# Reordering of row gathers and accumulating row stores in the GpSimd tile loop of the expert phase

A Trainium2 kernel in raw Bass, reviewed for correctness before it was run.

## The reference

~~~python
import numpy as np
import jax
import jax.numpy as jnp
def _softmax(x, axis=-1):
    return jax.nn.softmax(x, axis=axis)
def _gelu(x):
    return jax.nn.gelu(x, approximate=True)
def _silu(x):
    return jax.nn.silu(x)
def _sigmoid(x):
    return jax.nn.sigmoid(x)
def _layernorm(x, axis=-1, eps=1e-05):
    m = jnp.mean(x, axis=axis, keepdims=True)
    v = jnp.var(x, axis=axis, keepdims=True)
    return (x - m) / jnp.sqrt(v + eps)
def _scatter_add(tgt, idx, src, axis=0):
    return tgt.at[idx].add(src)
def _segment_sum(src, seg, n):
    return jax.ops.segment_sum(src, seg, n)
kernel_name = 'mk_xattn_ffn_d1_seqx_r4_df0ea3'
def setup_inputs(seed: int=0):
    np.random.seed(seed)
    _w = jnp.asarray
    def _rec_inputs():
        import jax
        import jax.numpy as jnp
        _rk = jax.random.key(seed)
        x = 7.22e-05 + 1 * jax.random.normal(jax.random.fold_in(_rk, 1), (2, 1024, 256), jnp.float32)
        _lenS = 1024 - jax.random.randint(jax.random.fold_in(_rk, 7), (2,), 0, max(1, 1024 // 4) + 1, jnp.int32)
        _lenS2 = 64 - jax.random.randint(jax.random.fold_in(_rk, 8), (2,), 0, max(1, 64 // 4) + 1, jnp.int32)
        _ctx_1024P = jax.random.normal(jax.random.fold_in(_rk, 11), (2, 16, 256), jnp.float32)
        _ctx_1024c = jax.random.dirichlet(jax.random.fold_in(_rk, 511), 0.3 * jnp.ones((16,), jnp.float32), (2, 64))
        _ctx_1024t = jnp.einsum('bsk,bkd->bsd', _ctx_1024c, _ctx_1024P)
        _ctx_1024t = _ctx_1024t * jax.lax.rsqrt(jnp.mean(jnp.square(_ctx_1024t)) + 1e-12) * 0.953939
        ctx_1024 = 4.13588e-05 + 0.999923 * (_ctx_1024t + 0.3 * jax.random.normal(jax.random.fold_in(_rk, 611), (2, 64, 256), jnp.float32))
        _validS = jnp.arange(1024)[None, :] < _lenS[:, None]
        _validS2 = jnp.arange(64)[None, :] < _lenS2[:, None]
        _causal = jnp.tril(jnp.ones((1024, 1024), dtype=bool))
        mask_SxS2_bk0 = jnp.logical_not(jnp.broadcast_to(_validS2[0:1, :], (1024, 64)))
        return (x, ctx_1024, mask_SxS2_bk0)
    x, ctx_1024, mask_SxS2_bk0 = _rec_inputs()
    def _L0_xattn_setup():
        import jax, jax.numpy as jnp
        import numpy as np
        B, T, D, H = (4, 512, 256, 16)
        DH = D // H
        key = jax.random.key(seed)
        ks = jax.random.split(key, 8)
        scale = 1.0 / np.sqrt(D)
        return {'q': jax.random.normal(ks[0], (B, T, D), dtype=jnp.float32), 'k': jax.random.normal(ks[1], (B, T, D), dtype=jnp.float32), 'v': jax.random.normal(ks[2], (B, T, D), dtype=jnp.float32), 'wq': jax.random.normal(ks[3], (D, D), dtype=jnp.float32) * scale, 'wk': jax.random.normal(ks[4], (D, D), dtype=jnp.float32) * scale, 'wv': jax.random.normal(ks[5], (D, D), dtype=jnp.float32) * scale, 'wo': jax.random.normal(ks[6], (D, D), dtype=jnp.float32) * scale, 'mask': jnp.tril(jnp.ones((T, T), dtype=bool))}
    _L0_xattn_all = _L0_xattn_setup()
    _L0_xattn_in = {k: v for k, v in _L0_xattn_all.items() if k in ('wq', 'wk', 'wv', 'wo')}
    del _L0_xattn_all
    def _L0_ffn_setup():
        import jax, jax.numpy as jnp
        import numpy as np
        TOP_K = 2
        key = jax.random.key(seed)
        k0, k1, k2, k3, k4 = jax.random.split(key, 5)
        B, S, H, I, E = (4, 512, 256, 704, 8)
        s_h = 1.0 / np.sqrt(H)
        s_i = 1.0 / np.sqrt(I)
        return {'x': jax.random.normal(k0, (B, S, H), jnp.float32), 'w_router': jax.random.normal(k1, (E, H), jnp.float32) * s_h, 'w_gate': jax.random.normal(k2, (E, I, H), jnp.float32) * s_h, 'w_up': jax.random.normal(k3, (E, I, H), jnp.float32) * s_h, 'w_down': jax.random.normal(k4, (E, H, I), jnp.float32) * s_i}
    _L0_ffn_all = _L0_ffn_setup()
    _L0_ffn_in = {k: v for k, v in _L0_ffn_all.items() if k in ('w_router', 'w_gate', 'w_up', 'w_down')}
    del _L0_ffn_all
    return {'x': x, 'ctx_1024': ctx_1024, 'mask_SxS2_bk0': mask_SxS2_bk0, 'L0_xattn_wq': _L0_xattn_in['wq'], 'L0_xattn_wk': _L0_xattn_in['wk'], 'L0_xattn_wv': _L0_xattn_in['wv'], 'L0_xattn_wo': _L0_xattn_in['wo'], 'L0_ffn_w_router': _L0_ffn_in['w_router'], 'L0_ffn_w_gate': _L0_ffn_in['w_gate'], 'L0_ffn_w_up': _L0_ffn_in['w_up'], 'L0_ffn_w_down': _L0_ffn_in['w_down']}
def reference(x, ctx_1024, mask_SxS2_bk0, L0_xattn_wq, L0_xattn_wk, L0_xattn_wv, L0_xattn_wo, L0_ffn_w_router, L0_ffn_w_gate, L0_ffn_w_up, L0_ffn_w_down):
    import jax
    import jax.numpy as jnp
    def _L0_xattn_ref(q, k, v, wq, wk, wv, wo, mask):
        import jax, jax.numpy as jnp
        import numpy as np
        B, T, D, H = (4, 512, 256, 16)
        DH = D // H
        Bq, Tq, C = q.shape
        Tk = k.shape[1]
        qh = (q @ wq.T).reshape(Bq, Tq, H, DH).transpose(0, 2, 1, 3)
        kh = (k @ wk.T).reshape(Bq, Tk, H, DH).transpose(0, 2, 1, 3)
        vh = (v @ wv.T).reshape(Bq, Tk, H, DH).transpose(0, 2, 1, 3)
        att = jnp.einsum('bhqd,bhkd->bhqk', qh, kh) / np.sqrt(DH)
        att = jnp.where(mask[None, None, :, :], att, -jnp.inf)
        att = jax.nn.softmax(att, axis=-1)
        out = jnp.einsum('bhqk,bhkd->bhqd', att, vh)
        out = out.transpose(0, 2, 1, 3).reshape(Bq, Tq, C)
        return out @ wo.T
    def _L0_ffn_ref(x, w_router, w_gate, w_up, w_down):
        import jax, jax.numpy as jnp
        import numpy as np
        TOP_K = 2
        B, S, H = x.shape
        E = w_router.shape[0]
        xf = x.reshape(-1, H)
        logits = jnp.einsum('th,eh->te', xf, w_router)
        probs = jax.nn.softmax(logits, axis=-1)
        topw, topi = jax.lax.top_k(probs, TOP_K)
        topw = topw / jnp.sum(topw, axis=-1, keepdims=True)
        onehot = (topi[..., None] == jnp.arange(E)).astype(x.dtype)
        combine = jnp.einsum('tk,tke->te', topw, onehot)
        gate = jax.nn.silu(jnp.einsum('th,eih->eti', xf, w_gate))
        up = jnp.einsum('th,eih->eti', xf, w_up)
        down = jnp.einsum('eti,ehi->eth', gate * up, w_down)
        out = jnp.einsum('eth,te->th', down, combine)
        return out.reshape(B, S, H)
    x = x + _L0_xattn_ref(_layernorm(x, axis=-1), ctx_1024, ctx_1024, L0_xattn_wq, L0_xattn_wk, L0_xattn_wv, L0_xattn_wo, mask_SxS2_bk0)
    x = x + _L0_ffn_ref(_layernorm(x, axis=-1), L0_ffn_w_router, L0_ffn_w_gate, L0_ffn_w_up, L0_ffn_w_down)
    return x
_drawn_inputs = setup_inputs
def setup_inputs(seed=0):
    import zlib
    import numpy as np
    out = dict(_drawn_inputs(seed))
    spreads = {}
    factors = {}
    for name, (base, spread) in spreads.items():
        noise = np.random.default_rng([zlib.crc32(name.encode()), seed]).standard_normal(out[name].shape)
        drawn = base * np.exp(spread * noise) if base else spread * noise
        out[name] = jnp.asarray(drawn.astype(out[name].dtype))
    for name, factor in factors.items():
        out[name] = (out[name] * factor).astype(out[name].dtype)
    return out
~~~

## The kernel before

This version passed the check below.

Parts that the change does not touch are left out, as marked.

~~~python
from contextlib import ExitStack
import concourse.bass as bass
from concourse import mybir
F32 = mybir.dt.float32
F16 = mybir.dt.float16
BF16 = mybir.dt.bfloat16
I32 = mybir.dt.int32
U32 = mybir.dt.uint32
U8 = mybir.dt.uint8
ALU = mybir.AluOpType
ACT = mybir.ActivationFunctionType
AX = mybir.AxisListType
P = 128
B, T, D = 2, 1024, 256
S2, H = 64, 16
DH = D // H
E, I = 8, 704
N = B * T
KC = D // P
NT = N // P
GT = 4
G = NT // GT
GB = G // B
GW = GT * P
HC = H // KC
PAIRS = H // 2
TOPK = 2
TILES = TOPK * N // P + E - 1
IC = -(-I // P)
IL = I - (IC - 1) * P
CW = I // 2
EPS = 1e-5
NEWTON_STEPS = 2 + 3 * 4
ZSCALE = 256.0
HALF_RANGE = 8192.0
LOOPS = (TILES - 3) // 2
M_STEP, PAY_STEP, MEM_STEP = 13, 48, 62
FIRST = 1
CONST_A, CONST_B = 7, 15
LO_UNIT = 4096.0
def block_kernel(nc, x, ctx_t, mask, wq, wk, wv, wo, w_router, w_gu, w_dn, w_dn_last, out):
    ctx = ExitStack()
    with ctx:
        def sb(name, shape, dt=F32):
            return ctx.enter_context(nc.sbuf_tensor(name, shape, dt))
        def sem(name):
            return ctx.enter_context(nc.semaphore(name))
        z_rows = nc.dram_tensor("z_rows", [N, D], F32, kind="Internal").ap()
# ... lines 49 to 71 left out
        used = [0]
        def cut(words, region=None):
            at = used[0]
            used[0] += words
# ... lines 76 to 86 left out
        NI = TOPK * NT
        TC = TILES + 1
# ... lines 89 to 137 left out
        psum = ctx.enter_context(nc.psum_tensor("psum", [P, 8, 512], F32))
# ... lines 139 to 183 left out
        l_prod = sem("l_prod")
        l_ready = sem("l_ready")
        wsq_ready = sem("wsq_ready")
        wsq_whole = sem("wsq_whole")
        scale_link = sem("scale_link")
        scale_ready = sem("scale_ready")
        hi_done = sem("hi_done")
        lo_done = sem("lo_done")
        route = sem("route")
        dexp = sem("dexp")
        counts = sem("counts")
        map_prod = sem("map_prod")
        idx_ready = sem("idx_ready")
        g_moved = sem("g_moved")
        s_moved = sem("s_moved")
        gathered = [sem(f"gathered{i}") for i in range(2)]
        added = [sem(f"added{i}") for i in range(2)]
        tz_prod = sem("tz_prod")
        zhi_ready = sem("zhi_ready")
        zlo_ready = sem("zlo_ready")
        gu_prod = sem("gu_prod")
        gate_ready = sem("gate_ready")
        hid_ready = sem("hid_ready")
        th_prod = sem("th_prod")
        hta_ready = sem("hta_ready")
        htb_ready = sem("htb_ready")
        y_prod = sem("y_prod")
        y_ready = sem("y_ready")
        small_used = [0]
        names = {}
        def rt(name, shape=(NI,)):
            words = 1
            for s in shape:
                words *= s
            if name not in names:
                rows = -(-words // NI)
                names[name] = (small_used[0], rows)
                small_used[0] += rows
                assert small_used[0] <= 40
            at, rows = names[name]
            v = small[:, at:at + rows].rearrange("p a n -> p (a n)")[:, 0:words]
            if len(shape) == 2:
                v = v.rearrange("p (a b) -> p a b", a=shape[0])
            if len(shape) == 3:
                v = v.rearrange("p (a b c) -> p a b c", a=shape[0], b=shape[1])
            return v
        block = ctx.enter_context(nc.Block())
        @block.sync
        def _(sp):
            for s in (hid_ready, gate_ready):
                sp.sem_inc(s, FIRST)
            sp.dma_start(wk_s, wk).then_inc(ld["kv"], 16)
            sp.dma_start(ctx_s, ctx_t).then_inc(ld["kv"], 16)
            sp.dma_start(wv_s, wv).then_inc(ld["kv"], 16)
            x_v = x.rearrange("(g j p) d -> g p j d", j=GT, p=P)
            out_v = out.rearrange("(g j p) d -> g p j d", j=GT, p=P)
            z_v = z_rows.rearrange("(g j p) d -> g p j d", j=GT, p=P)
            sp.dma_start(x_s[:, 0], x_v[0]).then_inc(x_loaded[0], 16)
            sp.dma_start(wq_s[:], wq).then_inc(ld["wq"], 16)
            sp.dma_start(mask_s[:], mask).then_inc(ld["mask"], 16)
            sp.dma_start(x_s[:, 1], x_v[1]).then_inc(x_loaded[1], 16)
            sp.dma_start(wo_s[:], wo).then_inc(ld["wo"], 16)
            sp.dma_start(wr_s[:], w_router).then_inc(ld["wr"], 16)
            for e in range(4):
                sp.dma_start(gu_raw(e), w_gu[e]).then_inc(raw_loaded[e], 16)
            for g in range(2, G):
                sp.dma_start(x_s[:, g], x_v[g]).then_inc(x_loaded[g], 16)
            for e in range(4, E):
                sp.dma_start(gu_raw(e), w_gu[e]).then_inc(raw_loaded[e], 16)
            for g in range(G):
                sp.wait_ge(x1_ready, (g + 1) * GT)
                sp.dma_start(out_v[g], x_s[:, g]).then_inc(x1_stored, 16)
                sp.wait_ge(z_ready, (g + 1) * GT)
                sp.dma_start(z_v[g], z_s[:]).then_inc(z_stored[g % 2], 16)
            sp.wait_ge(l_ready, NT)
            sp.dma_start(dn, w_dn).then_inc(dn_loaded, 16)
            sp.dma_start(dn_last, w_dn_last).then_inc(dn_loaded, 16)
        @block.gpsimd
        def _(pool):
            made = [0]
            def const(ins):
                made[0] += 1
                ins.then_inc(const_done, 1)
                pool.wait_ge(const_done, made[0])
            const(pool.memset(ident[:], 0.0))
            const(pool.affine_select(out=ident[:], in_=ident[:], compare_op=ALU.not_equal, fill=1.0, base=0,
                                     pattern=[[-1, P]], channel_multiplier=1))
            const(pool.tensor_copy(ident16[:], ident[:]))
            const(pool.memset(head_of_row[:], DH ** -0.5))
            const(pool.affine_select(out=head_of_row[:], in_=head_of_row[:], compare_op=ALU.is_ge, fill=0.0,
                                     base=0, pattern=[[-DH, HC]], channel_multiplier=1))
            const(pool.affine_select(out=head_of_row[:], in_=head_of_row[:], compare_op=ALU.is_ge, fill=0.0,
                                     base=DH - 1, pattern=[[DH, HC]], channel_multiplier=-1))
            const(pool.memset(v_pad[:], 0.0))
            assert made[0] == CONST_A
            const(pool.memset(before[:], 1.0))
            const(pool.affine_select(out=before[:], in_=before[:], compare_op=ALU.is_gt, fill=0.0, base=0,
                                     pattern=[[1, P]], channel_multiplier=-1))
            const(pool.memset(ones16[:], 1.0))
            const(pool.iota(iota_i[:], pattern=[[1, P]], base=0, channel_multiplier=0))
            const(pool.tensor_copy(iota_f[:], iota_i[:]))
            const(pool.iota(tok1_i[:], pattern=[[P, NT]], base=1, channel_multiplier=1))
            const(pool.tensor_copy(tok1[:], tok1_i[:]))
            const(pool.tensor_scalar(first_key[:], iota_f[:, 0:E], -1.0, float(E), ALU.mult, ALU.add))
            assert made[0] == CONST_B
            def rescale(g, which, src, dst, ready):
                link, base = nt_link[which], g * NEWTON_STEPS
                var, root, tmp = (newton[:, which, i] for i in range(3))
                def step(ins):
                    nonlocal base
                    base += 1
                    ins.then_inc(link, 1)
                    pool.wait_ge(link, base)
                pool.wait_ge(mv_ready[which], (g + 1) * GT)
                step(pool.tensor_scalar(var, mv[:, which, :, 1], EPS, None, ALU.add))
                step(pool.tensor_scalar(root.bitcast(I32), var.bitcast(I32), -0.5, float(0x5F3759DF),
                                        ALU.mult, ALU.add))
                for i in range(3):
                    step(pool.tensor_tensor(tmp, root, root, ALU.mult))
                    step(pool.tensor_tensor(tmp, tmp, var, ALU.mult))
                    step(pool.tensor_scalar(tmp, tmp, -0.5, 1.5, ALU.mult, ALU.add))
                    step(pool.tensor_tensor(root, root, tmp, ALU.mult))
                for j in range(GT):
                    pool.tensor_scalar(dst[:, j], src[:, j], mv[:, which, j, 0:1], root[:, j:j + 1],
                                       ALU.subtract, ALU.mult).then_inc(ready, 1)
            def norm_x(g):
                if g:
                    pool.wait_ge(x_turned, g * GT)
                rescale(g, 0, x_s[:, g], xn, xn_ready)
            def norm_z(g):
                if g:
                    pool.wait_ge(zt_prod, g * GT)
                    pool.wait_ge(z_stored[(g - 1) % 2], 16 * ((g + 1) // 2))
                rescale(g, 1, x_s[:, g], z_s, z_ready)
            def widen(g):
                for j in range(GT):
                    pool.wait_ge(rinv_ready, g * GT + j + 1)
                    if g and j == 0:
                        pool.wait_ge(o_prod, g * KC)
                    pool.tensor_copy(rinv_w[:, j], rinv[:, j].unsqueeze(2).broadcast_to([P, H, DH]))\
                        .then_inc(rinv_wide, 1)
            def scales(g):
                pool.wait_ge(wsq_ready, 2 * g + 2)
                pool.partition_all_reduce(wsq_all[:], wsq[:], P, bass.bass_isa.ReduceOp.add)\
                    .then_inc(wsq_whole, 1)
                pool.wait_ge(wsq_whole, g + 1)
                base = g * 6
                s2, we = wsq_all[:], wexp[:, 2 * g:2 * g + 2]
                def step(ins):
                    nonlocal base
                    base += 1
                    ins.then_inc(scale_link, 1)
                    pool.wait_ge(scale_link, base)
                step(pool.tensor_scalar(s2, s2, 2.0 ** -100, None, ALU.max))
                k = s2.bitcast(I32)
                step(pool.tensor_scalar(k, k, 2.0 ** -24, 63.5, ALU.mult, ALU.add))
                step(pool.tensor_scalar(we.bitcast(I32), k, 2.0 ** 23, None, ALU.mult))
                step(pool.tensor_scalar(k, k, -2.0 ** 23, 254 * 2.0 ** 23, ALU.mult, ALU.add))
                step(pool.tensor_scalar(winv[:, 2 * g:2 * g + 2], we, 1.0 / (HALF_RANGE * ZSCALE), None,
                                        ALU.mult))
                step(pool.tensor_scalar(wscale[:, 2 * g:2 * g + 2], s2, HALF_RANGE, None, ALU.mult))
                pool.sem_inc(scale_ready, 1)
            norm_x(0)
            for g in range(G):
                if g < G - 1:
                    norm_x(g + 1)
                if g:
                    norm_z(g - 1)
                scales(g)
                widen(g)
            norm_z(G - 1)
            pool.wait_ge(idx_ready, 1)
            pool.wait_ge(x1_stored, 16 * G)
            for i in range(2):
                pool.wait_ge(z_stored[i], 16 * (G // 2))
            def gather(t, s):
                pool.tensor_copy(g_cur[:, s:s + 1], g_idx[:, bass.ds(t, 1)]).then_inc(g_moved, 1)
                pool.wait_ge(g_moved, t + 1)
                pool.sem_inc(waited, 1)
                pool.indirect_dma_start(
                    out=z_in[:, s], out_offset=None, in_=z_rows,
                    in_offset=bass.IndirectOffsetOnAxis(ap=g_cur[:, s:s + 1], axis=0),
                    bounds_check=N - 1, oob_is_err=False).then_inc(gathered[s], 16)
            def add_rows(t, s, own, other):
                if own is not None:
                    pool.wait_ge(added[s], 16 * own)
                pool.tensor_copy(s_cur[:, s:s + 1], s_idx[:, bass.ds(t, 1)]).then_inc(s_moved, 1)
                pool.wait_ge(s_moved, t + 1)
                pool.wait_ge(y_ready, t + 1)
                if other is not None:
                    pool.wait_ge(added[1 - s], 16 * other)
                pool.sem_inc(waited, 1)
                pool.indirect_dma_start(
                    out=out, out_offset=bass.IndirectOffsetOnAxis(ap=s_cur[:, s:s + 1], axis=0),
                    in_=y_out[:, s], in_offset=None, bounds_check=N - 1, oob_is_err=False,
                    compute_op=ALU.add).then_inc(added[s], 16)
            gather(0, 0)
            gather(1, 1)
            pool.wait_ge(tz_prod, 1)
            gather(2, 0)
            add_rows(0, 0, None, None)
            def pool_pair(r, fresh=False):
                for t, s, own, other in ((2 * r + 1, 1, None if fresh else r, r + 1), (2 * r + 2, 0, r + 1, r + 1)):
                    pool.wait_ge(tz_prod, t + 1)
                    gather(t + 2, s)
                    add_rows(t, s, own, other)
            pool_pair(0, fresh=True)
            with pool.Fori(1, LOOPS) as r:
                pool_pair(r)
            add_rows(TILES - 2, 1, LOOPS, LOOPS + 1)
            add_rows(TILES - 1, 0, LOOPS + 1, LOOPS + 1)
            for s in range(2):
                pool.wait_ge(added[s], 16 * (TILES // 2 + 1 - s))
        @block.scalar
        def _(act):
            act.wait_ge(ld["mask"], 16)
            act.activation(bias[:], mask_s[:], ACT.Copy, bias=-1.5e38, scale=1.5e38).then_inc(bias_done, 1)
            def move_front(g):
                act.wait_ge(x_turned, (g + 1) * GT)
                if g:
                    act.wait_ge(q_prod, g)
                for k in range(KC):
                    act.activation(xnt[:, k], ps_a[:, k], ACT.Copy).then_inc(xnt_ready, 1)
            def move_q(g):
                act.wait_ge(q_prod, g + 1)
                if g >= 2:
                    act.wait_ge(s_prod, (g - 1) * GT)
                for m in range(KC):
                    act.activation(qt2[:, g % 2, m], ps_a[:, m], ACT.Copy).then_inc(qt_ready, 1)
            def exps(g, j):
                n = g * GT + j
                act.wait_ge(s_shifted, n + 1)
                act.activation(s_buf[:, j % 2], s_buf[:, j % 2], ACT.Exp).then_inc(p_ready, 1)
            def move_pt(g, j):
                n = g * GT + j
                act.wait_ge(pt_prod, n + 1)
                if g:
                    act.wait_ge(o_prod, g * KC)
                for half in range(2):
                    act.activation(pt[:, 4 * half:4 * half + 4, j * P:(j + 1) * P],
                                   ps_p[:, half].rearrange("p (a n) -> p a n", a=4),
                                   ACT.Copy).then_inc(pt_ready, 1)
            def move_o(g, c):
                act.wait_ge(o_prod, g * KC + c + 1)
                if g:
                    act.wait_ge(ot_ready, (g - 1) * KC + c + 1)
                act.activation(o_raw[:, c], ps_o, ACT.Copy).then_inc(o_moved, 1)
            def move_z(g):
                for j in range(GT):
                    n = g * GT + j
                    act.wait_ge(zt_prod, n + 1)
                    if n >= 2:
                        act.wait_ge(l_prod, n - 1)
                    act.activation(zt[:, j % 2], (ps_o, ps_n)[j % 2][:, 0:KC * P]
                                   .rearrange("p (k n) -> p k n", k=KC), ACT.Copy).then_inc(zt_ready, 1)
            def squares(g, i):
                e = 2 * g + i
                act.wait_ge(raw_loaded[e], 16)
                if g:
                    act.wait_ge(wsq_whole, g)
                    act.wait_ge(lo_done, 2 * g - 2)
                act.activation(gu_part(max(2 * g - 2, 0), i).bitcast(BF16), gu_raw(e), ACT.Square,
                               accum_out=wsq[:, i:i + 1]).then_inc(wsq_ready, 1)
            def high(e):
                act.wait_ge(scale_ready, e // 2 + 1)
                if e:
                    act.wait_ge(lo_done, e)
                act.activation(gu_part(e, 0), gu_raw(e), ACT.Copy, scale=wscale[:, e:e + 1])\
                    .then_inc(hi_done, 1)
            move_front(0)
            move_q(0)
            for g in range(G):
                exps(g, 0)
                squares(g, 0)
                if g:
                    move_o(g - 1, 0)
                    move_o(g - 1, 1)
                exps(g, 1)
                move_pt(g, 0)
                squares(g, 1)
                exps(g, 2)
                move_pt(g, 1)
                if g < G - 1:
                    move_front(g + 1)
                if g:
                    high(2 * g - 2)
                exps(g, 3)
                move_pt(g, 2)
                if g < G - 1:
                    move_q(g + 1)
                if g:
                    move_z(g - 1)
                    high(2 * g - 1)
                move_pt(g, 3)
            for c in range(KC):
                move_o(G - 1, c)
            high(E - 2)
            high(E - 1)
            move_z(G - 1)
            act.wait_ge(route, 9)
            act.activation(rt("e", (NT,)), rt("d", (NT,)), ACT.Exp).then_inc(dexp, 1)
            def z_high(t):
                act.wait_ge(tz_prod, t + 1)
                act.activation(zt_hi, ps_z[:, 0:KC * P].rearrange("p (k n) -> p k n", k=KC), ACT.Copy,
                               scale=ZSCALE).then_inc(zhi_ready, 1)
            def act_tile(t, last=False):
                for c in range(2):
                    act.wait_ge(gu_prod, 4 * t + c + 1)
                    act.wait_ge(hid_ready, 2 * t + FIRST)
                    act.sem_inc(waited, 1)
                    act.activation(gate[:, c * CW:(c + 1) * CW], pg[:, c, 0:CW], ACT.Silu,
                                   scale=inv_tile[:, bass.ds(t, 1)]).then_inc(gate_ready, 1)
                if not last:
                    act.wait_ge(gu_prod, 4 * t + 4)
                    z_high(t + 1)
                act.wait_ge(th_prod, t + 1)
                act.activation(hidt[:, 0:4], ps_h[:, 0:512].rearrange("p (c n) -> p c n", c=4),
                               ACT.Copy).then_inc(hta_ready, 1)
            act.wait_ge(idx_ready, 1)
            z_high(0)
            act_tile(0)
            with act.Fori(1, TILES - 1) as t:
                act_tile(t)
            act_tile(TILES - 1, last=True)
        @block.vector
        def _(dve):
            def stats(g, which):
                for j in range(GT):
                    dve.bn_stats(st[:, which, j], x_s[:, g, j]).then_inc(st_done[which], 1)
                dve.wait_ge(st_done[which], (g + 1) * GT)
                if g:
                    dve.wait_ge(xn_ready if which == 0 else z_ready, g * GT)
                for j in range(GT):
                    dve.bn_aggr(mv[:, which, j], st[:, which, j]).then_inc(mv_ready[which], 1)
            dve.wait_ge(const_done, CONST_A)
            dve.wait_ge(x_loaded[0], 16)
            stats(0, 0)
            dve.wait_ge(kv_prod, 1)
            kv_ps = ps_s[:, 0, 0:2 * P].rearrange("p (m b k) -> p m b k", m=KC, b=B)
            for b in range(B):
                for m in range(KC):
                    dve.tensor_tensor(k_block[:, b, m], kv_ps[:, m, b].unsqueeze(1).broadcast_to([P, HC, S2]),
                                      head_of_row[:].unsqueeze(2).broadcast_to([P, HC, S2]), ALU.mult)
            v_ps = ps_s[:, 1].rearrange("p (b a h d) -> p b a h d", b=B, a=PAIRS, h=2)
            for half in range(2):
                last = dve.tensor_copy(v_pad[half * S2:(half + 1) * S2, :, :, half],
                                       v_ps[half * S2:(half + 1) * S2, :, :, half])
            last.then_inc(kv_built, 1)
            def shift(g, j):
                n = g * GT + j
                dve.wait_ge(s_prod, n + 1)
                ps3 = ps_s.rearrange("p b (h k) -> p (b h) k", h=HC)
                dve.tensor_reduce(mx[:, j % 2], ps3, AX.X, ALU.max).then_inc(mx_ready, 1)
                dve.wait_ge(mx_ready, n + 1)
                if n >= 2:
                    dve.wait_ge(pt_prod, n - 1)
                dve.tensor_tensor(s_buf[:, j % 2].rearrange("p (h k) -> p h k", h=H), ps3,
                                  mx[:, j % 2].unsqueeze(2).broadcast_to([P, H, S2]),
                                  ALU.subtract).then_inc(s_shifted, 1)
            def sums(g, j):
                n = g * GT + j
                dve.wait_ge(p_ready, n + 1)
                dve.tensor_reduce(ssum[:, j % 2], s_buf[:, j % 2].rearrange("p (h k) -> p h k", h=H),
                                  AX.X, ALU.add).then_inc(sum_ready, 1)
                dve.wait_ge(sum_ready, n + 1)
                if g:
                    dve.wait_ge(rinv_wide, n - GT + 1)
                dve.reciprocal(rinv[:, j], ssum[:, j % 2]).then_inc(rinv_ready, 1)
            def divide(g, c):
                dve.wait_ge(o_moved, g * KC + c + 1)
                if g and c == 0:
                    dve.wait_ge(a_prod, g * GT)
                dve.tensor_tensor(ot[:, c], o_raw[:, c], ps_n, ALU.mult).then_inc(ot_ready, 1)
            def add_x(g):
                for j in range(GT):
                    dve.wait_ge(a_prod, g * GT + j - j % 2 + 2)
                    dve.tensor_tensor(x_s[:, g, j], x_s[:, g, j],
                                      ps_a[:, j // 2, (j % 2) * D:(j % 2 + 1) * D],
                                      ALU.add).then_inc(x1_ready, 1)
                dve.wait_ge(x1_ready, (g + 1) * GT)
                stats(g, 1)
            def low(e):
                dve.wait_ge(hi_done, e + 1)
                dve.scalar_tensor_tensor(gu_part(e, 1), gu_raw(e), wscale[:, e:e + 1], gu_part(e, 0),
                                         ALU.mult, ALU.subtract).then_inc(lo_done, 1)
            def move_logits(g):
                for j in range(GT):
                    n = g * GT + j
                    dve.wait_ge(l_prod, n + 1)
                    dve.tensor_copy(logits[:, n], (ps_o, ps_n)[j % 2][:, KC * P:KC * P + E]).then_inc(l_ready, 1)
            for g in range(G):
                shift(g, 0)
                if g < G - 1:
                    dve.wait_ge(x_loaded[g + 1], 16)
                    stats(g + 1, 0)
                if g:
                    divide(g - 1, 0)
                    divide(g - 1, 1)
                shift(g, 1)
                sums(g, 0)
                if g:
                    add_x(g - 1)
                shift(g, 2)
                sums(g, 1)
                shift(g, 3)
                sums(g, 2)
                if g:
                    low(2 * g - 2)
                    move_logits(g - 1)
                    low(2 * g - 1)
# ... lines 594 to 629 left out
            m_step = steps[0]
            with nc.allow_low_precision(reason="counts up to 16 are exact in float16"):
                link(dve.tensor_reduce(n16[:], m16[:].rearrange("p n e -> p e n"), AX.X, ALU.add))
            assert (m_step, steps[0]) == (M_STEP, M_STEP + 1), steps
            w = rt("w", (TOPK, NT))
            dve.wait_ge(dexp, 1)
            link(dve.tensor_scalar(rt("den", (NT,)), rt("e", (NT,)), 1.0, None, ALU.add))
            link(dve.reciprocal(w[:, 0], rt("den", (NT,))))
            link(dve.tensor_tensor(w[:, 1], w[:, 0], rt("e", (NT,)), ALU.mult))
# ... lines 639 to 641 left out
            link(dve.tensor_tensor(wlo, w_all, whi16[:], ALU.subtract))
            link(dve.tensor_scalar(wlo, wlo, LO_UNIT, None, ALU.mult))
            dve.wait_ge(counts, 1)
            cnt_ps = ps_o[:, 0:E]
            rank_ps = ps_n[:, 0:NT * E].rearrange("p (n e) -> p n e", e=E)
            tiles = rt("tiles", (E,))
            link(dve.tensor_scalar(r_i32[:, 0:E], cnt_ps, float(P - 1), None, ALU.add))
            link(dve.tensor_scalar(r_i32[:, 0:E], r_i32[:, 0:E], 7, None, ALU.arith_shift_right))
            link(dve.tensor_copy(tiles, r_i32[:, 0:E]))
            ends = [rt("end0", (E,)), rt("end1", (E,))]
# ... lines 652 to 659 left out
            link(dve.tensor_tensor(start, end, tiles, ALU.subtract))
            link(dve.tensor_scalar(start, start, float(P), None, ALU.mult))
            slot = rt("slot", S3)
            pos = rt("pos", (TOPK, NT))
# ... lines 664 to 669 left out
            link(dve.tensor_copy(r_i32[:], pos_all))
            link(dve.tensor_scalar(r2_i32[:], r_i32[:], 7, None, ALU.arith_shift_right))
            link(dve.tensor_copy(col, r2_i32[:]))
            link(dve.tensor_scalar(r2_i32[:], r_i32[:], P - 1, None, ALU.bitwise_and))
            link(dve.tensor_copy(row, r2_i32[:]))
            link(dve.tensor_tensor(b_hot, iota_f[:].unsqueeze(1).broadcast_to([P, NI, P]),
# ... lines 676 to 688 left out
            link(dve.tensor_reduce(e_tile[:], cmp_t[:], AX.X, ALU.add))
            link(dve.tensor_scalar(e_tile[:], e_tile[:], float(E - 1), None, ALU.min))
            link(dve.tensor_copy(e_reg[:], e_tile[:]))
            link(dve.tensor_tensor(cmp_t[:], e_tile[:].unsqueeze(2).broadcast_to([P, TC, E]),
# ... lines 693 to 700 left out
            link(dve.tensor_scalar(slot_map[:, 1], slot_map[:, 0], 0.0, 4.0 * N, ALU.is_equal, ALU.mult))
            link(dve.tensor_scalar(slot_map[:, 0], slot_map[:, 0], -1.0, None, ALU.add))
            link(dve.tensor_tensor(slot_map[:, 0], slot_map[:, 0], slot_map[:, 1], ALU.add))
            dve.tensor_copy(s_idx[:], slot_map[:, 0]).then_inc(idx_ready, 1)
# ... lines 705 to 716 left out
            def weigh(t, s, turn):
                dve.wait_ge(y_prod, t + 1)
                if turn is not None:
                    dve.wait_ge(added[s], 16 * turn)
                dve.tensor_scalar(y_out[:, s], ps_y[:, 0:D], w_slot[:, bass.ds(t, 1)], None, ALU.mult)\
                    .then_inc(y_ready, 1)
            def turned(t):
# ... lines 724 to 731 left out
            def dve_tile(t, s, turn, last=False):
# ... lines 733 to 736 left out
                turned(t)
            dve_tile(1, 1, None)
            dve_tile(2, 0, None)
            with dve.Fori(1, LOOPS) as r:
                dve_tile(2 * r + 1, 1, r)
                dve_tile(2 * r + 2, 0, r)
            dve_tile(TILES - 2, 1, LOOPS)
            dve_tile(TILES - 1, 0, LOOPS, last=True)
            weigh(TILES - 1, 0, (TILES - 1) // 2)
        @block.tensor
        def _(pe):
# ... lines 748 to 800 left out
            def heads(g, c):
                if c == 0:
                    pe.wait_ge(pt_ready, 2 * (g + 1) * GT)
                    pe.wait_ge(rinv_wide, (g + 1) * GT)
                    if g:
                        pe.wait_ge(l_ready, g * GT)
                else:
                    pe.wait_ge(ot_ready, g * KC + c)
                for q in range(4):
# ... lines 810 to 892 left out
            def turn_z(t, s, turn):
# ... lines 894 to 896 left out
                for k in range(KC):
                    last = pe.transpose(ps_z[:, k * P:(k + 1) * P], z_in[:, s, k * P:(k + 1) * P], ident[:])
                last.then_inc(tz_prod, 1)
            def gate_up(t, e):
                pe.wait_ge(zhi_ready, t + 1)
                pe.wait_ge(zlo_ready, t + 1)
                for c in range(4):
                    if c < 2:
                        pe.wait_ge(gate_ready, 2 * t + FIRST)
                    else:
                        pe.wait_ge(hid_ready, 2 * t + FIRST)
                    passes = [(zt_hi, 0), (zt_hi, 1), (zt_lo, 0)]
# ... lines 909 to 947 left out
            pe_tile(2, 0, 1)
            with pe.Fori(1, LOOPS) as r:
                pe_tile(2 * r + 1, 1, r + 1)
                pe_tile(2 * r + 2, 0, r + 1)
            pe_tile(TILES - 2, 1, LOOPS + 1)
            pe_tile(TILES - 1, 0, 0, last=True)
            down(TILES - 1, expert_of(TILES - 1))
def lay_out(a):
    import numpy as np
    def rows(w):
        return np.ascontiguousarray(w.T.reshape(KC, P, w.shape[0]).transpose(1, 0, 2))
# ... lines 959 to 971 left out
def kernel(**inputs):
    import numpy as np
    import concourse.bacc as bacc
    from concourse.bass_utils import run_bass_kernel_spmd
    arrays = lay_out({k: np.asarray(v) for k, v in inputs.items()})
    nc = bacc.Bacc("TRN2", target_bir_lowering=False, num_devices=1)
    args = {k: nc.dram_tensor("in_" + k, v.shape, mybir.dt.from_np(v.dtype), kind="ExternalInput").ap()
            for k, v in arrays.items()}
    out = nc.dram_tensor("out", (N, D), F32, kind="ExternalOutput").ap()
# ... lines 981 to 984 left out
~~~

## The change

The GpSimd queue feeds the expert tiles with indirect gathers and retires them with accumulating scatters. The change issues the gather of tile t+3 as soon as the transposes of tile t+1 have freed its buffer, ahead of the scatter of tile t. That way the gather of tile t+3 no longer queues behind a wait for the weighted result of tile t. The loop is one trip shorter, and the last tiles are written out after it.

~~~diff
--- before.py
+++ after.py
@@ -380,17 +380,21 @@
             gather(0, 0)
             gather(1, 1)
             pool.wait_ge(tz_prod, 1)
             gather(2, 0)
-            add_rows(0, 0, None, None)
+            def pool_tile(t, s, own, other):
+                pool.wait_ge(tz_prod, t + 2)
+                gather(t + 3, 1 - s)
+                add_rows(t, s, own, other)
             def pool_pair(r, fresh=False):
-                for t, s, own, other in ((2 * r + 1, 1, None if fresh else r, r + 1), (2 * r + 2, 0, r + 1, r + 1)):
-                    pool.wait_ge(tz_prod, t + 1)
-                    gather(t + 2, s)
-                    add_rows(t, s, own, other)
+                pool_tile(2 * r + 1, 1, None if fresh else r, r + 1)
+                pool_tile(2 * r + 2, 0, r + 1, r + 1)
+            pool_tile(0, 0, None, None)
             pool_pair(0, fresh=True)
-            with pool.Fori(1, LOOPS) as r:
+            with pool.Fori(1, LOOPS - 1) as r:
                 pool_pair(r)
+            pool_tile(TILES - 4, 1, LOOPS - 1, LOOPS)
+            add_rows(TILES - 3, 0, LOOPS, LOOPS)
             add_rows(TILES - 2, 1, LOOPS, LOOPS + 1)
             add_rows(TILES - 1, 0, LOOPS + 1, LOOPS + 1)
             for s in range(2):
                 pool.wait_ge(added[s], 16 * (TILES // 2 + 1 - s))
~~~

## The check

The check is the build for the chip, then a run in the instruction-level simulator with its race detector on. The run must end, and the outputs must be finite and agree with the reference within bounds. The ways it can end:

A. it passes
B. a data race: two accesses to the same memory (SBUF, PSUM or DRAM) that nothing orders, a PSUM bank conflict among them
C. a semaphore race: a wait that different increments can meet, or an increment or clear that is not ordered with a wait and can change what the wait sees
D. deadlock or hang: instructions wait on each other for ever, whether the build finds the cycle, the simulator stops, or the run times out
E. NaN or inf turns up in an output or on the way
F. wrong values: finite, but they differ from the reference by more than the check allows
G. a read of memory that was never written or still holds another tile's data, or an access out of bounds
H. the build refuses the kernel: no space, an operand or instruction that the hardware rules do not allow, or a check of the builder such as low-precision accumulation
I. the chip stops the program with an error

## The review, before the run

The constants are TILES = 32 + 7 = 39 and LOOPS = 18. `Fori` excludes its end, as the Vector loop shows: r up to 17 reaches tile 36, followed by explicit tiles 37 and 38.

**Coverage.** Gathers 0, 1 and 2 come first, and `pool_tile(0, …)` gathers 3. The fresh pair gathers 4 and 5. `Fori(1, LOOPS - 1)` runs r = 1..16, which adds tiles 3..34 and gathers 6..37. `pool_tile(TILES - 4, …)` is tile 35 and gathers 38. Then tiles 36, 37 and 38 are added. Every tile is gathered once and added once, in rising order. `wait_ge(g_moved, t + 1)` and `wait_ge(s_moved, t + 1)` therefore still count correctly. The largest `g_idx` column inside the loop is 37.

**z_in and g_cur reuse.** `gather(t + 3, 1 - s)` overwrites the slot of tile t+1. `wait_ge(tz_prod, t + 2)` means the transposes of tile t+1 are complete. Those transposes needed its gather to have landed, so the old `g_cur` column is free too. The old code also made gather n wait for `tz_prod` ≥ n−1, so this edge is unchanged. Slot parity holds: 38 goes to slot 0 and 37 to slot 1.

**gathered[s].** The Trainium skill's "DMA: Bandwidth & Descriptors" warns that two DMAs in flight on one semaphore can satisfy a wait early. Here the next gather of a slot is issued only after the Tensor engine has consumed the previous one. Each multiple of 16 therefore belongs to one gather.

**Scatter order on `out`.** The same page requires accumulating DMAs on the same bytes to be separated by semaphore waits.
- Tile 35 uses own 17 (tiles 1..33) and other 18 (tiles 0..34).
- Tile 36 uses 18 and 18.
- Tile 37 uses 18 and 19.
- Tile 38 uses 19 and 19.

Each add follows the completion of the one before it. `s_cur` is rewritten only after its own slot's add has finished. The final waits, 16·20 and 16·19, match 20 even and 19 odd tiles.

**Deadlock.** The new risk is that the queue waits for `tz_prod` ≥ t+2 before it adds tile t. In `act_tile(t)`, `z_high(t + 1)` waits for that same count and precedes the `hidt` copy that the down projection of tile t needs. So `tz_prod` t+2 already had to precede `y_prod` t+1 and `y_ready` t+1. The added wait creates no new requirement.

The transpose of tile t+1 needs gather t+1, which is issued at step t−2 or in the prologue. On the Vector side, `dve_tile(t)` weighs tile t−1 and needs only add t−3, which is already issued. For t = 0, gather 1 is issued before any wait on `tz_prod` and `weigh` for tile 0 has turn None. At the tail, gather 38 is issued at step 35, so `tz_prod` can reach 39.

**Lost incidental ordering.** This place deserves the least trust. Gather t+2 used to follow the `y_ready` wait of tile t−1; now it follows only that of tile t−2. The transposes of tile t+2 can therefore run before `weigh(t − 1)` has read `ps_y`. A hidden down projection that relied on this accident would race.

The down projection of tile t needs `htb_ready` from `turned(t)`. That call closes `dve_tile(t)`, and the `turn` arguments together with the trailing `weigh(TILES - 1, …)` place `weigh(t - 1)` inside the same call. The Vector queue thus orders the `ps_y` read before the next write. `y_out` has its explicit `added[s]` wait. For `ps_z`, `gate_up(t)` waits on `zhi_ready` and `zlo_ready`; its place before the next transposes is in lines not shown.

**Other points.**
- At most two gathers and one add are in flight, as before.
- `waited` gets the same number of increments, and no visible line waits on it.
- Shapes, dtypes, arithmetic and the order of additions are untouched. Padding rows see the same slot history.
- The register expressions have the same form as before, with t + 3 in place of t + 2.

Chances: A 93%, B 2%, C 1%, D 2%, E 0.3%, F 0.7%, G 0.4%, H 0.4%, I 0.2%.
Forecast: A

## The result

The version passed the check.

## Why

The change moves one operation. The gather that followed `add_rows` of tile t−1 now precedes it. The result says that the check found no fault in the new order. The code, as far as it is printed, shows why as follows.

**Trip count.** TILES is 39 and LOOPS is 18. `Fori(1, LOOPS - 1)` takes r from 1 to 16. `pool_pair(r)` covers tiles 2r+1 and 2r+2, so the loop retires tiles 3 to 34 and gathers 6 to 37. `pool_tile(TILES - 4, 1, LOOPS - 1, LOOPS)` retires 35 and gathers 38, and three `add_rows` calls finish with 36, 37 and 38. Keeping the old bound `LOOPS` with this tail would retire 35 and 36 twice and issue a gather for a tile 39 (not run).

**Buffer reuse.** `gather(t + 3, 1 - s)` writes the slot that held tile t+1. `pool.wait_ge(tz_prod, t + 2)` holds it until the transposes of tile t+1 are done. In terms of the gathered tile n, both versions wait for `tz_prod` ≥ n−1. With `t + 1` left in that wait, the gather could overwrite `z_in` before tile t+1 had been read (not run). With slot `s` instead of `1 - s`, it would hit tile t+2, whose gather may still be in flight (not run).

**Accumulation into `out`.** One token goes to two experts, so neighbouring tiles can hold the same row. The Trainium skill's "DMA: Bandwidth & Descriptors" says an accumulating DMA can lose a write unless it waits for the earlier DMA's semaphore. The unrolled tile 35 is r = 17 of the pair formula: own 17 for odd tiles 1 to 33, other 18 for even tiles 0 to 34. Tile 36 has 18 and 18. An `other` of 17 for tile 35 would let it overlap tile 34's add (not run).

**No cycle.** For t up to 35 the Pool queue now waits for `tz_prod` ≥ t+2 before it adds tile t. On the scalar queue `z_high(t + 1)` waits for that same count and stands ahead of the `hidt` copy of tile t. If the down projection waits for that copy, as `hta_ready` suggests, then `y_ready` ≥ t+1 already implied the new wait. The transposes of tile t+1 need gather t+1, which is issued at step t−2 or in the prologue, before the add of tile t.

**Looser order.** Gather t+2 no longer follows `y_ready` of tile t−1, so the Tensor engine may turn tile t+2 earlier. Its PSUM reuse must rest on its own waits. `gate_up` shows `zhi_ready` and `zlo_ready`, but the bodies of `down`, `pe_tile` and part of `turn_z` are left out. The pass with the race detector on says nothing unordered was found there. It does not show which hidden wait does the work, or whether the kernel became faster.

## On a chip

The pass leaves open the real timing of the indirect DMAs, whose gathers now start earlier relative to the adds. By the DMA page, the ordering that a kernel author has between such transfers is the completion semaphore. The printed waits on `added` are of that kind for `out`. `tz_prod` is raised by the transposes that read the buffers, and the wait of those transposes for their gather is in lines left out. The PSUM ordering also rests partly on lines left out, and no chip run is shown.

## The review in hindsight

The forecast was right. Two steps decided it. One was the full count of tiles, which shows the shortened loop and the written-out tail retire each tile once, with own and other values that match the pair formula. The other was the argument that `z_high(t + 1)` already put `tz_prod` ≥ t+2 ahead of the result of tile t, so the new wait adds no cycle.

The review also looked for an ordering that the old code gave by accident, the `y_ready` wait in front of the next gather, and named it as the least trusted place. That was the right question for a change that moves an instruction earlier past a wait.

One step is firmer in wording than its support: "The down projection of tile t needs `htb_ready` from `turned(t)`." The bodies of `down` and `turned` and most of `dve_tile` are left out, so this is an inference from names and from the `turn` arguments. The same holds for the dependence on the `hidt` copy in the deadlock argument. The pass is consistent with both but does not show the lines.

## What to carry to other kernels

When an operation in a software pipeline moves earlier past a wait, restate its guards in terms of the tile it touches, and check that the wait on the previous reader of its buffer is unchanged. Then ask what else the passed wait ordered by accident, and find an explicit wait for each such pair. When a loop loses a trip and the tail is written out, put the missing trip's index into the loop's formula and compare every count. Accumulating DMAs onto shared rows need a completion wait between them in the tail as well as in the loop.
